# A change to a kernel

A Trainium2 kernel in Tile for eight cores. Each change is traced through the code before it is run; then its result is given, and at the end why.

## The inputs

From the reference program:

~~~python
kernel_name = 'mk_adj_ffn_d1_adj_r2_e0c368'
~~~

The reference program's inputs, by name, type and shape, before any split over the cores:

~~~text
x: bfloat16 [128, 64, 128]
adj: bfloat16 [64, 64]
L0_gnn_W1: bfloat16 [256, 128]
L0_gnn_b1: bfloat16 [256]
L0_gnn_g1: bfloat16 [256]
L0_gnn_be1: bfloat16 [256]
L0_gnn_W2: bfloat16 [128, 256]
L0_gnn_b2: bfloat16 [128]
L0_gnn_g2: bfloat16 [128]
L0_gnn_be2: bfloat16 [128]
L0_ffn_router_w: bfloat16 [8, 128]
L0_ffn_w1: bfloat16 [8, 341, 128]
L0_ffn_w2: bfloat16 [8, 128, 341]
L0_ffn_w3: bfloat16 [8, 341, 128]
~~~

## The kernel

This version passes the check below.

~~~python
import concourse.bass as bass
import concourse.tile as tile
from concourse import mybir
from concourse.libnrt import PhysicalAddress, fabric_of
from concourse.replica_groups import get_dma_mask_from_physical, logical_to_physical_core_id
BF = mybir.dt.bfloat16
F32 = mybir.dt.float32
AF = mybir.ActivationFunctionType
ALU = mybir.AluOpType
AX = mybir.AxisListType
ET = mybir.EngineType
EPS = 1e-5
TOK = 1024
NT = 8
E, H, C = 8, 341, 128
T, Q = 11, 31
NG = 2
KP = 124
NCH = NG * T
HU = 114
CAP = 64
def input_shard_spec():
    return {"x": (("core_a", "core_b", "hbm"), None, None)}
def kernel(tc, ins, outs):
    nc = tc.nc
    with (
        tc.sbuf_pool(name="const", bufs=1) as cp,
        tc.sbuf_pool(name="act", bufs=4) as wp,
        tc.psum_pool(name="ps", bufs=1) as pp,
        tc.manual_schedule(engines={ET.PE, ET.Activation, ET.DVE, ET.Pool, ET.SP}),
    ):
        body(tc, nc, ins, outs[0], cp, wp, pp)
def body(tc, nc, ins, out, cp, wp, pp):
    V, S, G, PE = nc.vector, nc.scalar, nc.gpsimd, nc.tensor
    group = [list(range(8))]
    def sb(shape, dt, name, pool=cp, **kw):
        return pool.tile(shape, dt, name=name, **kw)
    def psum(name, tag, dt):
        return pp.tile([128, 512 if dt is F32 else 1024], dt, name=name, tag=tag, bufs={"g": 6, "w": 1, "d": 1}[tag])
    def psg(name, dt=F32):
        return psum(name, "g", dt)
    def psw(name, dt=F32):
        return psum(name, "w", dt)
    def psd(name, dt=F32):
        return psum(name, "d", dt)
    x_tok = sb([128, NT, C], BF, "x_tok")
    adj = sb([128, 64], BF, "adj")
    xr = ins["x"].rearrange("b n c -> (b n) c").rearrange("(t p) c -> p t c", p=128)
    w1n = sb([128, 2, 128], BF, "w1n")
    w2n = sb([128, 256], BF, "w2n")
    rwn = sb([8, 128], BF, "rwn")
    bn = sb([128, 6], BF, "bn")
    nat = {nm: sb([KP, NG, T * C], BF, nm + "nat") for nm in ("w1", "w3")}
    nat["w2"] = sb([C, E, H], BF, "w2nat")
    for t in (0, 2):
        nc.sync.dma_start(out=x_tok[:, t:t + 2, :], in_=xr[:, t:t + 2, :])
    nc.sync.dma_start(out=w1n[:], in_=ins["L0_gnn_W1"].rearrange("(j p) c -> p j c", p=128))
    for t in (4, 6):
        nc.sync.dma_start(out=x_tok[:, t:t + 2, :], in_=xr[:, t:t + 2, :])
    nc.sync.dma_start(out=w2n[:], in_=ins["L0_gnn_W2"][:, :])
    nc.sync.dma_start(out=rwn[:], in_=ins["L0_ffn_router_w"][:, :])
    for nm in ("w1", "w3"):
        nc.sync.dma_start(
            out=nat[nm][:],
            in_=ins["L0_ffn_" + nm].rearrange("e h c -> (e h c)").rearrange("(g p f) -> p g f", g=NG, p=KP))
    rank = nc.sync.partition_id()
    epsc = sb([128, 1], F32, "epsc")
    V.memset(epsc[:], EPS)
    warm = sb([128, 1], F32, "warm")
    S.activation(warm[:], epsc[:], AF.Sqrt)
    ones_f = sb([128, 128], F32, "ones_f")
    id_f = sb([128, 128], F32, "id_f")
    id2 = sb([64, 2, 64], F32, "id2")
    a64 = sb([64, 2, 64], F32, "a64")
    mhalf = sb([128, 4], F32, "mhalf")
    V.memset(mhalf[:], -0.5)
    G.memset(ones_f[:], 1.0)
    G.affine_select(out=id_f[:], in_=ones_f[:], compare_op=ALU.is_equal, fill=0.0, base=0,
                    pattern=[[-1, 128]], channel_multiplier=1)
    G.dma_start(out=adj[:], in_=ins["adj"][:, :].unsqueeze(0).to_broadcast([2, 64, 64]))
    G.dma_start(out=bn[:, 0:2], in_=ins["L0_gnn_g1"].rearrange("(j p) -> p j", p=128))
    G.dma_start(out=bn[:, 2:4], in_=ins["L0_gnn_be1"].rearrange("(j p) -> p j", p=128))
    jmat = sb([128, 1], BF, "jmat")
    V.memset(jmat[:], 1.0 / C)
    ident = sb([128, 128], BF, "ident")
    V.tensor_copy(ident[:], id_f[:])
    offd = sb([128, 64], BF, "offd")
    for pb in (slice(0, 64), slice(64, 128)):
        V.tensor_scalar(offd[pb, :], id_f[pb, pb], -1.0, 1.0, ALU.mult, ALU.add)
    cmat = sb([128, 128], BF, "cmat")
    V.tensor_scalar(cmat[:], id_f[:], -1.0 / C, None, ALU.add)
    def keep_warm(ps, n):
        for _ in range(n):
            PE.matmul(ps[:, 0:128], lhsT=ident[:], rhs=ident[:], start=True, stop=True)
    idle0 = psw("idle0")
    keep_warm(idle0, 13)
    twice = lambda m: m.unsqueeze(1).to_broadcast([64, 2, 64])
    flat = lambda m: m.rearrange("p a b -> p (a b)")
    V.tensor_copy(id2[:], twice(id_f[0:64, 0:64]))
    dg = psg("dg")
    st = sb([128, NT, 6], F32, "st")
    mv = sb([128, NT, 2], F32, "mv")
    rstd = sb([128, NT], F32, "rstd")
    xTn = sb([128, 2, 512], BF, "xTn")
    w1T = sb([128, 256], BF, "w1T_gnn")
    w1c = sb([128, 256], BF, "w1c")
    w2T = sb([128, 264], BF, "w2T_gnn")
    gs = sb([128, NT, 256], BF, "gs")
    junk = sb([128, 64], F32, "junk")
    rsum = sb([128, 1], F32, "rsum")
    dinv = sb([128, 1], F32, "dinv")
    ahs = sb([64, 3, 64], F32, "ahs")
    V.memset(ahs[:], 0.0)
    ahT = sb([128, 128], BF, "ahT")
    def ln_stats(t):
        V.bn_stats(st[:, t, :], x_tok[:, t, :])
    def ln_aggr(t):
        V.bn_aggr(mv[:, t, :], st[:, t, :])
    def ln_sqrt(hf):
        sl = slice(4 * hf, 4 * hf + 4)
        S.activation(rstd[:, sl], mv[:, sl, 1], AF.Sqrt, bias=epsc[:, 0:1], scale=1.0)
    def ln_rec(hf):
        sl = slice(4 * hf, 4 * hf + 4)
        V.reciprocal(rstd[:, sl], rstd[:, sl])
    xT_ps = [psd("xT_ps0", BF), psg("xT_ps1", BF)]
    def x_trans(ts):
        for t in ts:
            PE.transpose(xT_ps[t // 4][:, t % 4 * 128:(t % 4 + 1) * 128], x_tok[:, t, :], ident[:])
    g_ps = {}
    def lin1(t):
        if t % 2 == 0:
            g_ps[t] = psg(f"g{t}")
        g = g_ps[t // 2 * 2][:, (t % 2) * 256:(t % 2) * 256 + 256]
        g_ps[t, 0] = g
        PE.matmul(g, lhsT=xTn[:, t // 4, (t % 4) * 128:(t % 4 + 1) * 128], rhs=w1c[:], start=True, stop=True)
    def lin1_out(t, eng):
        if eng is S:
            S.activation(gs[:, t, :], g_ps[t, 0], AF.Identity, scale=rstd[:, t:t + 1])
        else:
            eng.tensor_scalar(gs[:, t, :], g_ps[t, 0], rstd[:, t:t + 1], None, ALU.mult)
    x_trans(range(4))
    keep_warm(idle0, 1)
    wt_ps = psg("wt_ps", BF)
    for j in range(2):
        PE.transpose(wt_ps[:, j * 128:(j + 1) * 128], w1n[:, j, :], ident[:])
    keep_warm(idle0, 2)
    x_trans(range(4, 6))
    S.copy(xTn[:, 0, :], xT_ps[0][:, 0:512])
    for t in range(4):
        ln_stats(t)
    G.tensor_tensor(a64[:], twice(adj[0:64, :]), id2[:], ALU.add)
    upto = sb([128, 128], BF, "upto")
    iot = sb([128, CAP, 8], BF, "iot")
    G.affine_select(out=upto[:], in_=ones_f[:], compare_op=ALU.is_ge, fill=0.0, base=0,
                    pattern=[[1, 128]], channel_multiplier=-1)
    G.iota(iot[:], pattern=[[1, CAP], [0, 8]], base=1, channel_multiplier=0, allow_small_or_imprecise_dtypes=True)
    for t in range(4):
        ln_aggr(t)
    ln_sqrt(0)
    V.scalar_tensor_tensor(junk[:], adj[:], 1.0, offd[:], ALU.mult, ALU.mult, accum_out=rsum[:])
    PE.matmul(dg[:, 0:1], lhsT=flat(a64[:]), rhs=ones_f[0:64, 0:1], start=True, stop=True)
    S.copy(w1T[:], wt_ps[:, 0:256])
    S.activation(dinv[:], dg[:, 0:1], AF.Sqrt, bias=rsum[:, 0:1], scale=1.0)
    ln_stats(4)
    ln_rec(0)
    for t in (5, 6):
        ln_stats(t)
    w1c_ps = psg("w1c_ps")
    PE.matmul(w1c_ps[:, 0:256], lhsT=cmat[:], rhs=w1T[:], start=True, stop=True)
    S.copy(w1c[:], w1c_ps[:, 0:256])
    x_trans(range(6, 8))
    keep_warm(psg("idle1"), 2)
    V.reciprocal(dinv[:], dinv[:])
    V.tensor_scalar(ahs[:, 1, :], a64[:, 0, :], dinv[0:64, 0:1], None, ALU.mult)
    ln_stats(7)
    for t in range(4, 8):
        ln_aggr(t)
    for t in range(4):
        lin1(t)
    ahT_ps = psw("ahT_ps")
    for b in range(2):
        PE.matmul(ahT_ps[:, 64 * b:64 * b + 64], lhsT=flat(ahs[:, 1 - b:3 - b, :]), rhs=id_f[0:64, 0:64],
                  start=True, stop=True)
    S.copy(xTn[:, 1, :], xT_ps[1][:, 0:512])
    lin1_out(0, S)
    lin1_out(1, S)
    lin1_out(2, V)
    lin1_out(3, V)
    ln_sqrt(1)
    S.activation(ahT[:], ahT_ps[:, 0:128], AF.Identity, scale=dinv[:, 0:1])
    S.dma_start(out=nat["w2"][:], in_=ins["L0_ffn_w2"].rearrange("e c h -> c e h"))
    ln_rec(1)
    for t in range(4, 8):
        lin1(t)
    for j in range(2):
        PE.transpose(wt_ps[:, 256 + j * 128:256 + (j + 1) * 128], w2n[:, j * 128:(j + 1) * 128], ident[:])
    PE.transpose(wt_ps[:, 512:520], rwn[:], ident[0:8, 0:8])
    for t in range(4, 8):
        lin1_out(t, V if t == 6 else S)
    S.copy(w2T[:], wt_ps[:, 256:520])
    h_ps = [[None, None], [None, None]]
    st1 = sb([128, 2, 2, 6], F32, "st1")
    for nh in range(2):
        for j in range(2):
            p = psg(f"h{j}{nh}")
            for t in range(4):
                PE.matmul(p[:, t * 128:(t + 1) * 128], lhsT=gs[:, 4 * nh + t, j * 128:(j + 1) * 128], rhs=ahT[:],
                          start=True, stop=True)
            V.bn_stats(st1[:, j, nh, :], p[:])
            h_ps[j][nh] = p
    G.dma_start(out=bn[:, 4:5], in_=ins["L0_gnn_g2"].rearrange("(j p) -> p j", p=128))
    G.dma_start(out=bn[:, 5:6], in_=ins["L0_gnn_be2"].rearrange("(j p) -> p j", p=128))
    xT = sb([128, 2, 512], BF, "xT")
    def reorder(eng, dst, src, **kw):
        d = dst.rearrange("c (a b p) -> c a p b", a=2, b=2)
        s = src.rearrange("c (a p b) -> c a p b", a=2, b=2)
        if kw:
            eng.activation(d, s, AF.Identity, **kw)
        else:
            eng.copy(d, s)
    wT = {nm: sb([128, E, 3 * HU], BF, nm + "T") for nm in ("w1", "w3")}
    w2p = sb([C, E, 3 * HU], BF, "w2p")
    w2x = sb([HU, 3 * E, C], BF, "w2x")
    for m in (wT["w1"], wT["w3"], w2p):
        G.memset(m[:, :, H:], 0.0)
    def wtrans(nm, j0):
        ps = {0: psg, 16: psd, 8: psw}[j0](f"tp{nm}{j0}", BF)
        n = min(8, NCH - j0)
        for i in range(n):
            g, t = divmod(j0 + i, T)
            PE.transpose(ps[:, i * KP:(i + 1) * KP], nat[nm][:, g, t * C:(t + 1) * C], ident[0:KP, 0:KP])
        def evac(eng):
            for g in range(NG):
                a, b = max(j0, g * T), min(j0 + n, g * T + T)
                if a < b:
                    d = wT[nm][:, 4 * g:4 * g + 4, (a - g * T) * Q:(b - g * T) * Q]
                    (S.copy if eng is S else V.tensor_copy)(
                        d.rearrange("c e (t q) -> c t e q", q=Q),
                        ps[:, (a - j0) * KP:(b - j0) * KP].rearrange("c (t e q) -> c t e q", e=4, q=Q))
        return evac
    def w2_perm(e0, e1):
        G.tensor_copy(w2p[:, e0:e1, 0:H].rearrange("c e (t q) -> c e t q", q=Q),
                      nat["w2"][:, e0:e1, :].rearrange("c e (q t) -> c e t q", t=T))
    def w2_trans(b, ps, a=0, z=8):
        for i in range(a, z):
            e, k = divmod(8 * b + i, 3)
            PE.transpose(ps[0:HU, i * C:(i + 1) * C], w2p[:, e, k * HU:(k + 1) * HU], ident[:])
        def evac(eng, a=0, z=8):
            (S.copy if eng is S else V.tensor_copy)(
                w2x[:, 8 * b + a:8 * b + z, :].rearrange("p a b -> p (a b)"), ps[0:HU, a * C:z * C])
        return evac
    def exchange(src, n, name):
        rcv = sb([128, 8, n], F32, name)
        with tc.collective(replica_groups=group, shared_outs=[rcv[:]], sems=1, stream=name) as cc:
            inc = cc.remote_dma_broadcast_einops(rcv[:], src, remote_sem=cc.sems[0], repeat="R p f -> S p R f")
            cc.wait_inc(cc.sems[0], inc, acquire=[rcv[:]])
        return rcv
    G.tensor_copy(xT[:, 0, :].rearrange("c (a b p) -> c a p b", a=2, b=2),
                  xTn[:, 0, :].rearrange("c (a p b) -> c a p b", a=2, b=2))
    reorder(S, xT[:, 1, :], xTn[:, 1, :])
    rwc_ps = psw("rwc_ps")
    PE.matmul(rwc_ps[:, 0:8], lhsT=cmat[:], rhs=w2T[:, 256:264], start=True, stop=True)
    rwf = sb([128, 16], F32, "rwf")
    rwb = sb([128, 2, 16], BF, "rwb")
    S.copy(rwf[:, 0:8], rwc_ps[:, 0:8])
    r1 = exchange(st1[:].rearrange("p a b c -> p (a b c)"), 24, "bn1")
    G.tensor_copy(rwf[:, 8:16:2], rwf[:, 1:8:2])
    G.tensor_copy(rwf[:, 9:16:2], rwf[:, 0:8:2])
    wtrans("w1", 0)(S)
    ev = wtrans("w1", 16)
    ev1 = wtrans("w1", 8)
    ev1(S)
    ev(V)
    ev3 = [wtrans("w3", 0), wtrans("w3", 16), wtrans("w3", 8)]
    keep_warm(psg("idle3"), 8)
    bnf = sb([128, 6], F32, "bnf")
    V.tensor_copy(bnf[:], bn[:])
    V.tensor_copy(rwb[:, 0, :], rwf[:])
    V.tensor_tensor(rwb[:, 1, :], rwf[:], rwb[:, 0, :], ALU.subtract)
    cmg = sb([128, 128], F32, "cmg")
    rwg = sb([128, 16], F32, "rwg")
    G.tensor_scalar(cmg[:], cmat[:], bnf[:, 4:5], 1.0, ALU.mult, ALU.mult)
    G.tensor_scalar(rwg[:], rwf[:], bnf[:, 4:5], 1.0, ALU.mult, ALU.mult)
    w2_perm(0, 1)
    mv1 = sb([128, 2, 2], F32, "mv1")
    sd1 = sb([128, 2], F32, "sd1")
    rs1 = sb([128, 2], F32, "rs1")
    gm1 = sb([128, 2], F32, "gm1")
    bi1 = sb([128, 2], F32, "bi1")
    nbe1 = sb([128, 1], F32, "nbe1")
    V.tensor_scalar(nbe1[:], bnf[:, 3:4], -1.0, None, ALU.mult)
    for j in range(2):
        V.bn_aggr(mv1[:, j, :], r1[:, :, 12 * j:12 * j + 12])
    S.activation(sd1[:], mv1[:, :, 1], AF.Sqrt, bias=epsc[:, 0:1], scale=1.0)
    V.tensor_tensor(gm1[:], mv1[:, :, 0], bnf[:, 0:2], ALU.mult)
    V.scalar_tensor_tensor(bi1[:, 0:1], sd1[:, 0:1], bnf[:, 2:3], gm1[:, 0:1], ALU.mult, ALU.subtract)
    V.scalar_tensor_tensor(bi1[:, 1:2], sd1[:, 1:2], nbe1[:, 0:1], gm1[:, 1:2], ALU.mult, ALU.add)
    V.reciprocal(rs1[:], sd1[:])
    w2s = sb([128, 2, 128], BF, "w2s")
    for j in range(2):
        G.tensor_scalar(w2s[:, j, :], w2T[:, j * 128:(j + 1) * 128], rs1[:, j:j + 1], 1.0, ALU.mult, ALU.mult)
    w2_perm(1, 3)
    u = sb([128, 2, TOK], BF, "u")
    for nh in range(2):
        sl = slice(nh * 512, (nh + 1) * 512)
        S.activation(u[:, 0, sl], h_ps[0][nh][:], AF.Relu, bias=bi1[:, 0:1], scale=bnf[:, 0:1])
        V.tensor_scalar(u[:, 1, sl], h_ps[1][nh][:], bnf[:, 1:2], bi1[:, 1:2], ALU.mult, ALU.max)
    def reorder_v(dst, src):
        V.tensor_scalar(dst.rearrange("c (a b p) -> c a p b", a=2, b=2),
                        src.rearrange("c (a p b) -> c a p b", a=2, b=2), nml[:, 0:1], None, ALU.add)
    ob = sb([128, 2, 512], BF, "ob")
    st2 = sb([128, 2, 6], F32, "st2")
    mvl = sb([128, 2], F32, "mvl")
    nml = sb([128, 1], F32, "nml")
    o_ps = []
    for nh in range(2):
        p = psg(f"o{nh}")
        for j in range(2):
            PE.matmul(p[:], lhsT=w2s[:, j, :],
                      rhs=u[:, j, nh * 512:(nh + 1) * 512], start=(j == 0), stop=(j == 1))
        if nh == 0:
            ev3[1](V)
        V.bn_stats(st2[:, nh, :], p[:])
        o_ps.append(p)
    r2 = exchange(st2[:].rearrange("p a b -> p (a b)"), 12, "bn2")
    ev3[2](S)
    ev3[0](S)
    ev2 = [w2_trans(0, psg("tpw20", BF))]
    ev2[0](S, 0, 4)
    xm = [psg("xm0"), psw("xm1")]
    tile_of = lambda m, t: m[:, t // 4, (t % 4) * 128:(t % 4 + 1) * 128]
    def centred(hf, src, w, start):
        for i in range(4):
            PE.matmul(xm[hf][:, i * 128:(i + 1) * 128], lhsT=tile_of(src, 4 * hf + i), rhs=w,
                      start=start and i == 0, stop=False, skip_group_check=True)
    def logits(src, w, start):
        for i in range(8):
            for k in range(2):
                PE.matmul(lg[:, i * 8:(i + 1) * 8], lhsT=tile_of(src, i), rhs=w[:, k, i % 2 * 8:i % 2 * 8 + 8],
                          start=start and i == 0 and k == 0, stop=False, skip_group_check=True)
    for hf in range(2):
        centred(hf, xT, cmat[:], True)
    lg = psd("lg")
    logits(xT, rwb, True)
    idle2 = psg("idle2")
    keep_warm(idle2, 22)
    V.bn_aggr(mvl[:], st2[:].rearrange("p a b -> p (a b)"))
    V.tensor_scalar(nml[:], mvl[:, 0:1], -1.0, None, ALU.mult)
    reorder(S, ob[:, 0, :], o_ps[0][:], bias=nml[:, 0:1], scale=1.0)
    reorder_v(ob[:, 1, :], o_ps[1][:])
    w2_perm(3, 5)
    mv2 = sb([128, 2], F32, "mv2")
    sd2 = sb([128, 1], F32, "sd2")
    rs2 = sb([128, 1], F32, "rs2")
    s2 = sb([128, 1], F32, "s2")
    dmg = sb([128, 1], F32, "dmg")
    t2 = sb([128, 1], F32, "t2")
    t2b = sb([128, 1], BF, "t2b")
    cms = sb([128, 128], BF, "cms")
    rsf = sb([128, 16], F32, "rsf")
    rsb = sb([128, 2, 16], BF, "rsb")
    V.bn_aggr(mv2[:], r2[:].rearrange("p a b -> p (a b)"))
    ev2[0](S, 4, 8)
    S.activation(sd2[:], mv2[:, 1:2], AF.Sqrt, bias=epsc[:, 0:1], scale=1.0)
    zb = sb([128, 1], F32, "zb")
    S.activation(zb[:], sd2[:], AF.Silu, scale=0.0)
    V.scalar_tensor_tensor(dmg[:], mvl[:, 0:1], mv2[:, 0:1], bnf[:, 4:5], ALU.subtract, ALU.mult)
    V.reciprocal(rs2[:], sd2[:])
    V.tensor_scalar(cms[:], cmg[:], rs2[:, 0:1], None, ALU.mult)
    V.scalar_tensor_tensor(t2b[:], dmg[:], rs2[:, 0:1], bnf[:, 5:6], ALU.mult, ALU.add)
    V.tensor_scalar(rsf[:], rwg[:], rs2[:, 0:1], None, ALU.mult)
    V.tensor_copy(rsb[:, 0, :], rsf[:])
    V.tensor_tensor(rsb[:, 1, :], rsf[:], rsb[:, 0, :], ALU.subtract)
    w2_perm(5, 6)
    w2_perm(6, 8)
    ohl = sb([128, 2, 2, 128], BF, "ohl")
    G.memset(ohl[:], 0.0)
    V.scalar_tensor_tensor(t2[:], dmg[:], rs2[:, 0:1], bnf[:, 5:6], ALU.mult, ALU.add)
    V.tensor_tensor(s2[:], rs2[:], bnf[:, 4:5], ALU.mult)
    t2row = t2b[:, 0:1].to_broadcast([128, 128])
    def centred_t2(hf):
        PE.matmul(xm[hf][:].rearrange("p (t c) -> p t c", t=4), lhsT=t2row,
                  rhs=cmat[:].unsqueeze(1).to_broadcast([128, 4, 128]), start=False, stop=False, skip_group_check=True)
    centred(0, ob, cms[:], False)
    centred_t2(0)
    logits(ob, rsb, False)
    PE.matmul(lg[:, 0:64].rearrange("p (t e) -> p t e", e=16), lhsT=t2row,
              rhs=rwb[:, 0:1, :].to_broadcast([128, 4, 16]), start=False, stop=True, skip_group_check=True)
    centred_t2(1)
    centred(1, ob, cms[:], False)
    ones_b = sb([128, 1], BF, "ones_b")
    V.memset(ones_b[:], 1.0)
    m8 = sb([128, 8, 8], F32, "m8")
    mk = sb([128, 8, 8], BF, "mk")
    posm = sb([128, 8, 8], BF, "posm")
    flag = sb([1, 1], mybir.dt.int32, "flag")
    lgv = lg[:, 0:64].rearrange("p (t e) -> p t e", e=8)
    bc = lambda a: a.to_broadcast([128, 8, 8])
    sqj = sb([128, 128], BF, "sqj")
    ss = [sb([128, 4], F32, f"ss{h}") for h in range(2)]
    rs = sb([128, 8], F32, "rs")
    rr = sb([128, 8], F32, "rr")
    xh = sb([128, NT, 128], BF, "xh")
    def sumsq(hf, ts=range(4)):
        for t in ts:
            S.activation(sqj[:], xm[hf][:, t * 128:(t + 1) * 128], AF.Square, accum_out=ss[hf][:, t:t + 1])
    def rstd2(hf):
        sl = slice(4 * hf, 4 * hf + 4)
        V.tensor_scalar(rs[:, sl], ss[hf][:], 1.0 / C, EPS, ALU.mult, ALU.add)
        for a in (4 * hf, 4 * hf + 2) if hf == 0 else ():
            G.tensor_tensor(rr[:, a:a + 2], rs[:, a:a + 2], mhalf[:, 0:2], ALU.pow)
        if hf == 1:
            G.tensor_tensor(rr[:, sl], rs[:, sl], mhalf[:], ALU.pow)
    sumsq(0)
    sumsq(1)
    for t in range(8):
        V.max(m8[:, t, :], lgv[:, t, :])
    rstd2(0)
    V.tensor_tensor(mk[:], lgv, bc(m8[:, :, 1:2]), ALU.is_ge)
    ev2.append(w2_trans(1, psg("tpw21", BF), 0, 4))
    pos = psg("pos")
    PE.matmul(pos[:, 0:64], lhsT=upto[:], rhs=mk[:].rearrange("p t e -> p (t e)"), start=True, stop=True)
    PE.matmul(lg[0:1, 128:192], lhsT=ones_b[:], rhs=mk[:].rearrange("p t e -> p (t e)"), start=True, stop=True)
    keep_warm(idle2, 4)
    ev22 = w2_trans(2, psg("tpw22", BF))
    ev2[1](V, 0, 4)
    V.tensor_tensor(posm[:], pos[:, 0:64].rearrange("p (t e) -> p t e", e=8), mk[:], ALU.mult)
    def xhat(t, eng):
        src = xm[t // 4][:, (t % 4) * 128:(t % 4 + 1) * 128]
        if eng is S:
            S.activation(xh[:, t, :], src, AF.Identity, scale=rr[:, t:t + 1])
        else:
            V.tensor_scalar(xh[:, t, :], src, rr[:, t:t + 1], None, ALU.mult)
    oh = sb([128, NT, CAP, 8], BF, "oh")
    xs = [sb([128, 4, 2, 4, CAP], BF, f"xs{h}") for h in range(2)]
    def onehot(eng, t, dst):
        eng.tensor_tensor(dst, iot[:], posm[:, t:t + 1, :].to_broadcast([128, CAP, 8]), ALU.is_equal)
    def to_slots(t, m, dst, eng, nm):
        p = psg(f"{nm}{t}")
        PE.matmul(p[:], lhsT=xh[:, t, :], rhs=m.rearrange("p k i -> p (k i)"), start=True, stop=True)
        def evac(e=eng, a0=0, a1=4):
            (S.copy if e is S else V.tensor_copy)(
                dst[:, a0:a1, (t % 4) // 2, t % 2::2, :], p[:].rearrange("c (k a i) -> c a i k", a=4, i=2)[:, a0:a1])
        return evac
    dd, th, den, ex, em, em2 = (sb([128, 8, 8], F32, n) for n in ("dd", "th", "den", "ex", "em", "em2"))
    gt = sb([128, 8, 8], BF, "gt")
    s12 = sb([128, 8, 1], F32, "s12")
    def gates_a():
        V.tensor_tensor(dd[:], lgv, bc(m8[:, :, 0:1]), ALU.subtract)
    def gates_b(step):
        if step == 0:
            V.tensor_tensor(dd[:], dd[:], bc(rr[:].unsqueeze(2)), ALU.mult)
        if step == 1:
            S.activation(th[:], dd[:], AF.Tanh, bias=zb[:, 0:1], scale=0.5)
    def gates_c(step):
        if step == 0:
            G.tensor_scalar(den[:], th[:], -1.0, 1.0, ALU.mult, ALU.add)
            V.reciprocal(den[:], den[:])
            G.tensor_scalar(ex[:], th[:], 1.0, 1.0, ALU.add, ALU.mult)
            G.tensor_tensor(ex[:], ex[:], den[:], ALU.mult)
            G.tensor_tensor(em[:], ex[:], mk[:], ALU.mult)
        if step == 1:
            V.scalar_tensor_tensor(em2[:], ex[:], 1e-9, em[:], ALU.mult, ALU.add)
        if step == 2:
            V.tensor_reduce(s12[:, :, 0], em2[:], AX.X, ALU.add)
        if step == 3:
            V.reciprocal(s12[:], s12[:])
            G.tensor_tensor(gt[:], em[:], bc(s12[:]), ALU.mult)
    def gated(eng, t, dst, m):
        eng.tensor_tensor(dst, m.rearrange("p k i -> p i k"), gt[:, t, :].unsqueeze(2).to_broadcast([128, 8, CAP]), ALU.mult)
    ohT = sb([128, NT, 4, 128], BF, "ohT")
    def from_slots(t0, ms, dst, eng, nm):
        p = psg(f"{nm}{t0}", BF)
        for i, m in enumerate(ms):
            for a in range(4):
                PE.transpose(p[:, (4 * i + a) * 128:(4 * i + a + 1) * 128],
                             m[:, 2 * a:2 * a + 2, :].rearrange("p i k -> p (i k)"), ident[:])
        copy = S.copy if eng is S else V.tensor_copy
        if t0 == 4:
            for i, copy in enumerate((S.copy, V.tensor_copy)):
                copy(dst[:, i].rearrange("p a k -> p (a k)"), p[:, i * 512:(i + 1) * 512])
            return
        if t0 < 4:
            copy(dst.rearrange("p t a k -> p (t a k)"), p[:])
            return
        v = p[:].rearrange("p (t a k) -> p t a k", t=2, a=4)
        copy(dst[:, :, 0:3, :], v[:, :, 0:3, :])
        for k in range(2):
            ps = slice(64 * k, 64 * k + 64)
            V.tensor_copy(ohl[ps, :, k, :], v[ps, :, 3, :])
    x1T = sb([128, 2, 512], BF, "x1T")
    def resid(hf):
        G.tensor_scalar(x1T[:, hf, :], ob[:, hf, :], s2[:, 0:1], t2[:, 0:1], ALU.mult, ALU.add)
        G.tensor_tensor(x1T[:, hf, :], x1T[:, hf, :], xT[:, hf, :], ALU.add)
    def up(src, n, nm, split=False):
        s = sb([HU, 512], BF, "s", wp, bufs=6)
        h = sb([HU, 512], BF, "h", wp, bufs=8)
        parts = (slice(0, 1), slice(1, 2)) if split else (slice(0, 2),)
        w = 512 // len(parts)
        ps = []
        for j, ss_ in enumerate(parts):
            ps.append((psg(f"p1_{nm}_{n}_{j}"), psg(f"p3_{nm}_{n}_{j}")))
            for p, nw in zip(ps[j], ("w1", "w3")):
                for i in range(2):
                    e, k = divmod(2 * n + i, 3)
                    x = src[:, e // 2, ss_, 1:3, :] if e % 2 else src[:, e // 2, ss_, 0:4:3, :]
                    PE.matmul(p[0:HU, i * w // 2:(i + 1) * w // 2].rearrange("p (s x k) -> p s x k", x=2, k=CAP),
                              lhsT=wT[nw][:, e, k * HU:(k + 1) * HU], rhs=x, start=True, stop=True)
        def cut(j, c):
            return s[:, c], h[:, c], ps[j][0][0:HU, c.start - j * w:c.stop - j * w], \
                ps[j][1][0:HU, c.start - j * w:c.stop - j * w]
        def act(c=slice(0, 512)):
            s_, _, p1, _ = cut(c.start // w, c)
            S.activation(s_, p1, AF.Silu)
        def fin(c=slice(0, 512)):
            s_, h_, _, p3 = cut(c.start // w, c)
            V.tensor_tensor(h_, p3, s_, ALU.mult)
        return h, act, fin
    def down(yb, h, n, split=False):
        for i in range(2):
            e, k = divmod(2 * n + i, 3)
            for s in range(2):
                bank, o = (yb[s], e % 2 * 128) if isinstance(yb, list) else (yb, (e % 2 * 2 + s) * 128)
                PE.matmul(bank[:, o:o + 128], lhsT=h[:, (2 * s + i if split else 2 * i + s) * 128:][:, 0:128],
                          rhs=w2x[:, 2 * n + i, :], start=(e % 2 == 0 and k == 0 and (s == 0 or isinstance(yb, list))),
                          stop=(k == 2), skip_group_check=True)
    def up_pair(n, sp):
        s = sb([HU, 512], BF, "s", wp, bufs=6)
        h = sb([HU, 512], BF, "h", wp, bufs=8)
        p1, p3 = (psg(f"{p}_q{sp}_{n}") for p in ("p1", "p3"))
        for p, nw in ((p1, "w1"), (p3, "w3")):
            for i in range(4):
                e, k = divmod(4 * n + i, 3)
                x = xs[1][:, e // 2, sp, 1:3, :] if e % 2 else xs[1][:, e // 2, sp, 0:4:3, :]
                PE.matmul(p[0:HU, i * 128:(i + 1) * 128].rearrange("p (x k) -> p x k", x=2),
                          lhsT=wT[nw][:, e, k * HU:(k + 1) * HU], rhs=x, start=True, stop=True)
        def act(c=slice(0, 512)):
            S.activation(s[:, c], p1[0:HU, c], AF.Silu)
        def fin(c=slice(0, 512)):
            V.tensor_tensor(h[:, c], p3[0:HU, c], s[:, c], ALU.mult)
        return h, act, fin
    def down_pair(banks, h, n):
        for i in range(4):
            e, k = divmod(4 * n + i, 3)
            bank, o, first = banks(e)
            PE.matmul(bank[:, o:o + 128], lhsT=h[:, i * 128:(i + 1) * 128], rhs=w2x[:, 4 * n + i, :],
                      start=first and k == 0, stop=(k == 2), skip_group_check=True)
    Y = [sb([128, 4, 2, 2, 128], BF, f"Y{h}") for h in range(2)]
    def y_half(eng, dst, src):
        (S.copy if eng is S else V.tensor_copy)(dst, src)
    Yl = sb([128, 2, 128], BF, "Yl")
    def combine_last(bank, o, t):
        for k in range(2):
            PE.matmul(bank[:, o:o + 128], lhsT=ohl[:, t - 6, k, :], rhs=Yl[:, (t + k) % 2, :],
                      start=False, stop=k == 1, skip_group_check=True)
    def y_out(a, yb):
        yt = sb([128, 2, 2, 128], BF, "yt", wp, bufs=3)
        S.copy(yt[:].rearrange("p e s c -> p (e s c)"), yb[:])
        nc.sync.dma_start(out=Y[0][0:64, a], in_=yt[0:64])
        for x in range(2):
            nc.sync.dma_start(out=Y[0][64:128, a, x], in_=yt[64:128, 1 - x])
    def y_out_pair(sp, yb, a, n, eng=V, parts=(0, 1)):
        v = yb[:, 0:n * 256].rearrange("p (a e c) -> p a e c", a=n, e=2)
        if 0 in parts:
            S.copy(Y[1][0:64, a:a + n, :, sp, :], v[0:64])
        for x in range(2) if 1 in parts else ():
            (S.copy if eng is S else V.tensor_copy)(Y[1][64:128, a:a + n, x, sp, :], v[64:128, :, 1 - x])
    def combine(bank, o, t, src, eps_, first, last):
        for a in eps_:
            PE.matmul(bank[:, o:o + 128], lhsT=ohT[:, t, a, :], rhs=src[:, a, t % 2, (t % 4) // 2, :],
                      start=first and a == eps_[0], stop=False, skip_group_check=True)
        if last:
            PE.matmul(bank[:, o:o + 128], lhsT=tile_of(x1T, t), rhs=ident[:], start=False, stop=t < 6,
                      skip_group_check=True)
    def overflow(hf):
        def own(shape, dt, name):
            return sb(shape, dt, f"{name}_o{hf}")
        p1, p3 = (psg(f"{n}_o{hf}") for n in ("p1", "p3"))
        psb = psw(f"psb_o{hf}", BF)
        xhT, gsm, gT, tsel, esel, gTd, gB, s, h = (
            own([128, 512], BF, "xhT"), own([128, 4, 8], BF, "gsm"), own([32, 128], BF, "gT"),
            own([32, 4], F32, "tsel"), own([32, 8], BF, "esel"), own([32, 4, 128], BF, "gTd"),
            own([HU, 512], BF, "gB"), own([HU, 512], BF, "s"), own([HU, 512], BF, "h"))
        for t in range(4):
            PE.transpose(psb[:, t * 128:(t + 1) * 128], xh[:, 4 * hf + t, :], ident[:])
        S.copy(xhT[:], psb[:, 0:512])
        V.scalar_tensor_tensor(gsm[:], posm[:, 4 * hf:4 * hf + 4, :], float(CAP), gt[:, 4 * hf:4 * hf + 4, :], ALU.is_gt,
                               ALU.mult)
        PE.transpose(psb[0:32, 512:640], gsm[:].rearrange("p t e -> p (t e)"), ident[:])
        V.tensor_copy(gT[:], psb[0:32, 512:640])
        idv = id_f[0:32, 0:32].rearrange("p (t e) -> p t e", e=8)
        V.tensor_reduce(tsel[:], idv, AX.X, ALU.add)
        for i in range(2):
            V.tensor_tensor(esel[:, i::2], idv[:, 0, i::2], idv[:, 2, i::2], ALU.add)
            for t in (1, 3):
                V.tensor_tensor(esel[:, i::2], esel[:, i::2], idv[:, t, 1 - i::2], ALU.add)
        V.tensor_tensor(gTd[:], gT[:].unsqueeze(1).to_broadcast([32, 4, 128]),
                        tsel[:].unsqueeze(2).to_broadcast([32, 4, 128]), ALU.mult)
        acc = psw(f"acc_o{hf}")
        for e in range(E):
            PE.matmul(p3[0:HU, :], lhsT=esel[:, e:e + 1].to_broadcast([32, HU]),
                      rhs=gTd[:].rearrange("p t k -> p (t k)"), start=True, stop=True)
            S.copy(gB[:], p3[0:HU, :])
            for k in range(3):
                ks = slice(k * HU, (k + 1) * HU)
                PE.matmul(p1[0:HU, :], lhsT=wT["w1"][:, e, ks], rhs=xhT[:], start=True, stop=True)
                PE.matmul(p3[0:HU, :], lhsT=wT["w3"][:, e, ks], rhs=xhT[:], start=True, stop=True)
                S.activation(s[:], p1[0:HU, :], AF.Silu)
                V.tensor_tensor(h[:], p3[0:HU, :], s[:], ALU.mult)
                V.tensor_tensor(h[:], h[:], gB[:], ALU.mult)
                PE.matmul(acc[:], lhsT=w2x[:, 3 * e + k, :], rhs=h[:], start=e == 0 and k == 0,
                          stop=e == E - 1 and k == 2)
        V.tensor_tensor(x1T[:, hf, :], x1T[:, hf, :], acc[:], ALU.add)
    yo = [sb([128, 512], BF, f"yo{hf}") for hf in range(2)]
    gath = sb([128, 8, 2, 512], BF, "gath")
    rank0 = lambda arm: arm.logical - arm.logical % 8
    orow = out.rearrange("b n c -> (b n) c").rearrange("(r h a p b) c -> h a p r (b c)", r=8, h=2, a=2, b=2)
    def evac(hf, o, n, bank, eng=S):
        (S.copy if eng is S else V.tensor_copy)(yo[hf][:, o:o + n], bank[:, 0:n])
    def send(cc, pieces):
        for arm in tc.SwitchCoreId([ET.Pool], n=128):
            r = arm.logical % 8
            dst = PhysicalAddress.from_phys(logical_to_physical_core_id(rank0(arm)))
            for k, hf, a, ps in pieces:
                cs = slice(a * 256, (a + 1) * 256)
                g = gath[ps, :, hf, cs]
                if r == 0:
                    if k == 0:
                        cc.wait_entry_barrier(synchronizes=[gath[:]])
                    cc.wait_inc(cc.sems[k], sum(
                        get_dma_mask_from_physical(logical_to_physical_core_id(arm.logical + q),
                                                   arm.pa.phys).bit_count() for q in range(1, 8)), acquire=[g])
                else:
                    cc.remote_dma(g[:, r, :], yo[hf][ps, cs], remote_sem=cc.sems[k], pid=dst.pnc, routing_id=dst.rid,
                                  dma_engine_mask=get_dma_mask_from_physical(arm.pa.phys, dst.phys))
        with tc.If(rank == 0):
            for hf, a in sorted({p[1:3] for p in pieces}):
                nc.sync.dma_start(out=orow[hf, a][:, 0:1, :], in_=yo[hf][:, a * 256:(a + 1) * 256].unsqueeze(1))
            for _, hf, a, ps in pieces:
                nc.sync.dma_start(out=orow[hf, a][ps, 1:8, :], in_=gath[ps, 1:8, hf, a * 256:(a + 1) * 256])
    ND = 12
    IF0, IF1 = 14, 16
    NQ = 6
    def moe(cc):
        hs, fv = {}, []
        yb = {}
        def banks(sp):
            def of(e):
                a = e // 2
                if (sp, a) == (1, 3):
                    return yb[sp, e], 0, True
                return yb[sp, a // 2], (a % 2 * 2 + e % 2) * 128, e % 4 == 0
            return of
        def downs(n):
            if n < ND:
                a = n // 3
                if n % 3 == 0:
                    yb[a] = (psd, psw)[a % 2](f"y0{a}")
                down(yb[a], hs.pop(n), n, split=n == 0)
                if n % 3 == 2:
                    y_out(a, yb[a])
                return
            sp, k = divmod(n - ND, NQ)
            if k % 3 == 0:
                yb[sp, k // 3] = (psd, psw)[k // 3](f"y1{sp}{k // 3}")
            if (sp, k) == (1, 4):
                for e in (6, 7):
                    yb[1, e] = psg(f"y1{e}")
            down_pair(banks(sp), hs.pop(n), k)
            if k % 3 == 2 and (sp, k) != (1, 5):
                y_out_pair(sp, yb[sp, k // 3], k // 3 * 2, 2, parts=(0, 1) if sp == 0 else (0,))
        def spread(n):
            if n == 0:
                evs[3](S, 1, 4)
                gates_a()
                gates_b(0)
            if n == 2:
                gates_b(1)
                gates_c(0)
            if n in (1, 2, 3, 4):
                xhat(n + 3, S)
            if n == 2:
                ev2.append(w2_trans(1, psg("tpw21b", BF), 4, 8))
            if n == 3:
                ev2[2](S, 4, 8)
                gates_c(1)
            if n == 4:
                gates_c(2)
            if n == 7:
                for t in range(4, 8):
                    gated(G, t, oh_g[:, t], oh[:, t])
                resid(1)
            if n in (3, 4, 5, 6):
                onehot(V, n + 1, oh[:, n + 1])
            if n == 4:
                gates_c(3)
                for t in range(4):
                    gated(G, t, oh_g[:, t], oh[:, t])
            if n == 5:
                ev22(V, 0, 4)
            if n == 6:
                ev22(V, 4, 8)
            if n in (6, 7, 8, 9):
                to_slots(n - 2, oh[:, n - 2], xs[1], S, "d")()
            if n in (10, 12, 15, 17):
                t0 = {10: 0, 12: 2, 15: 4, 17: 6}[n]
                from_slots(t0, [oh_g[:, t0], oh_g[:, t0 + 1]], ohT[:, t0:t0 + 2], V if n in (10, 15) else S, "t")
            if n == 8:
                fv.append(nc.values_load(flag[0:1, 0:1], engines=[ET.PE, ET.Activation, ET.DVE],
                                         min_val=1, max_val=128,
                                         skip_runtime_bounds_check_because="the number of a 128-token tile's tokens"))
            if n in (IF0, IF1):
                with tc.If(fv[0] > CAP):
                    overflow((IF0, IF1).index(n))
            if n == 18:
                bank = psg("yt0")
                for t in range(4):
                    combine(bank, t * 128, t, Y[0], range(4), t == 0, True)
                evac(0, 0, 512, bank)
                send(cc, [(a, 0, a, slice(0, 128)) for a in range(2)])
            if n == 21:
                bank = psg("yt1a")
                for t in (4, 5):
                    combine(bank, t % 2 * 128, t, Y[1], range(4), t == 4, True)
                evac(1, 0, 256, bank)
                send(cc, [(2, 1, 0, slice(0, 128))])
        for n in range(2 * ND):
            if n < ND:
                h, act, fin = up(xs[0], n, "0", split=n == 0)
            else:
                h, act, fin = up_pair((n - ND) % NQ, (n - ND) // NQ)
            hs[n] = h
            for c in (slice(0, 256), slice(256, 512)) if n in (0, 2 * ND - 1) else (slice(0, 512),):
                act(c)
                fin(c)
            spread(n)
            if n >= 2:
                downs(n - 2)
        y_out_pair(1, yb[1, 0], 0, 2, S, (1,))
        downs(2 * ND - 2)
        y_out_pair(1, yb[1, 1], 2, 1)
        last = [psg("yt6"), psg("yt7")]
        downs(2 * ND - 1)
        for t in (6, 7):
            combine(last[t - 6], 0, t, Y[1], (0, 1), True, True)
        for t in (6, 7):
            combine(last[t - 6], 0, t, Y[1], (2,), False, False)
        for e in (6, 7):
            (S.copy, V.tensor_copy)[e - 6](Yl[:, e - 6, :], yb[1, e][:, 0:128])
        for t in (6, 7):
            combine_last(last[t - 6], 0, t)
            evac(1, 256 + (t - 6) * 128, 128, last[t - 6], (S, V)[t - 6])
        send(cc, [(3 + k, 1, 1, slice(64 * k, 64 * k + 64)) for k in range(2)])
    oh_g = sb([128, NT, 8, CAP], BF, "oh_g")
    for t in range(4):
        xhat(t, S)
    for t in range(4):
        onehot(V, t, oh[:, t])
        if t == 0:
            rstd2(1)
    evs = [to_slots(t, oh[:, t], xs[0], S, "d") for t in range(4)]
    for t in range(4):
        evs[t](S if t < 2 else V, 0, 1)
    evs[0](S, 1, 4)
    evs[1](S, 1, 4)
    evs[2](V, 1, 4)
    V.tensor_reduce(flag[:], lg[0:1, 128:192], AX.X, ALU.max)
    resid(0)
    with tc.collective(replica_groups=group, shared_outs=[gath[:]], sems=6, stream="out") as cc:
        moe(cc)
~~~

## The check

Each version is built for the chip and then run in the instruction-level simulator with its race detector on. The run must end, and the outputs must be finite and agree with the reference within bounds. A version can fail by a data race, a semaphore race, a deadlock, NaN or inf, wrong values, a read of memory that it has not written, or a refusal by the build. The simulator fills memory that was never written with NaN and refuses most reads of bytes that still belong to an earlier tile. Tile gives a tile its slot at its first write; tiles of one tag take their slots in the order in which the code first writes them, while other ready work may be reordered; a deadlock over slots is found when the kernel is built. The race detector takes semaphore waits and drains, with what follows from them, as order. Queue order serves between TensorE's matmuls and transposes, except in the row-tile case below; on another engine it does not order a compute instruction's write after an earlier compute instruction's read, whatever the distance. It also counts as data races, when nothing orders them, two engines on one PSUM bank and 32-partition quadrant, reads included; two matmuls from different row tiles of one tiling mode into one bank and quadrant; and two Pool instructions in which different Q7 cores both read or both write the same 16 partitions, the cores being counted from each operand's start partition. A wait on an engine's compute instruction covers its earlier compute instructions. Most reads of SBUF or PSUM bytes last written under another tensor's name are refused, padding included.

## Change 1, to the kernel above

~~~diff
--- before.py
+++ after.py
@@ -492,46 +492,14 @@
     def resid(hf):
         G.tensor_scalar(x1T[:, hf, :], ob[:, hf, :], s2[:, 0:1], t2[:, 0:1], ALU.mult, ALU.add)
         G.tensor_tensor(x1T[:, hf, :], x1T[:, hf, :], xT[:, hf, :], ALU.add)
-    def up(src, n, nm, split=False):
+    def up(q, n):
         s = sb([HU, 512], BF, "s", wp, bufs=6)
         h = sb([HU, 512], BF, "h", wp, bufs=8)
-        parts = (slice(0, 1), slice(1, 2)) if split else (slice(0, 2),)
-        w = 512 // len(parts)
-        ps = []
-        for j, ss_ in enumerate(parts):
-            ps.append((psg(f"p1_{nm}_{n}_{j}"), psg(f"p3_{nm}_{n}_{j}")))
-            for p, nw in zip(ps[j], ("w1", "w3")):
-                for i in range(2):
-                    e, k = divmod(2 * n + i, 3)
-                    x = src[:, e // 2, ss_, 1:3, :] if e % 2 else src[:, e // 2, ss_, 0:4:3, :]
-                    PE.matmul(p[0:HU, i * w // 2:(i + 1) * w // 2].rearrange("p (s x k) -> p s x k", x=2, k=CAP),
-                              lhsT=wT[nw][:, e, k * HU:(k + 1) * HU], rhs=x, start=True, stop=True)
-        def cut(j, c):
-            return s[:, c], h[:, c], ps[j][0][0:HU, c.start - j * w:c.stop - j * w], \
-                ps[j][1][0:HU, c.start - j * w:c.stop - j * w]
-        def act(c=slice(0, 512)):
-            s_, _, p1, _ = cut(c.start // w, c)
-            S.activation(s_, p1, AF.Silu)
-        def fin(c=slice(0, 512)):
-            s_, h_, _, p3 = cut(c.start // w, c)
-            V.tensor_tensor(h_, p3, s_, ALU.mult)
-        return h, act, fin
-    def down(yb, h, n, split=False):
-        for i in range(2):
-            e, k = divmod(2 * n + i, 3)
-            for s in range(2):
-                bank, o = (yb[s], e % 2 * 128) if isinstance(yb, list) else (yb, (e % 2 * 2 + s) * 128)
-                PE.matmul(bank[:, o:o + 128], lhsT=h[:, (2 * s + i if split else 2 * i + s) * 128:][:, 0:128],
-                          rhs=w2x[:, 2 * n + i, :], start=(e % 2 == 0 and k == 0 and (s == 0 or isinstance(yb, list))),
-                          stop=(k == 2), skip_group_check=True)
-    def up_pair(n, sp):
-        s = sb([HU, 512], BF, "s", wp, bufs=6)
-        h = sb([HU, 512], BF, "h", wp, bufs=8)
-        p1, p3 = (psg(f"{p}_q{sp}_{n}") for p in ("p1", "p3"))
+        p1, p3 = (psg(f"{p}_q{q}_{n}") for p in ("p1", "p3"))
         for p, nw in ((p1, "w1"), (p3, "w3")):
             for i in range(4):
                 e, k = divmod(4 * n + i, 3)
-                x = xs[1][:, e // 2, sp, 1:3, :] if e % 2 else xs[1][:, e // 2, sp, 0:4:3, :]
+                x = xs[q // 2][:, e // 2, q % 2, 1:3, :] if e % 2 else xs[q // 2][:, e // 2, q % 2, 0:4:3, :]
                 PE.matmul(p[0:HU, i * 128:(i + 1) * 128].rearrange("p (x k) -> p x k", x=2),
                           lhsT=wT[nw][:, e, k * HU:(k + 1) * HU], rhs=x, start=True, stop=True)
         def act(c=slice(0, 512)):
@@ -539,7 +507,7 @@
         def fin(c=slice(0, 512)):
             V.tensor_tensor(h[:, c], p3[0:HU, c], s[:, c], ALU.mult)
         return h, act, fin
-    def down_pair(banks, h, n):
+    def down(banks, h, n):
         for i in range(4):
             e, k = divmod(4 * n + i, 3)
             bank, o, first = banks(e)
@@ -553,13 +521,13 @@
         for k in range(2):
             PE.matmul(bank[:, o:o + 128], lhsT=ohl[:, t - 6, k, :], rhs=Yl[:, (t + k) % 2, :],
                       start=False, stop=k == 1, skip_group_check=True)
-    def y_out(a, yb):
+    def y_out(sp, yb, a):
         yt = sb([128, 2, 2, 128], BF, "yt", wp, bufs=3)
-        S.copy(yt[:].rearrange("p e s c -> p (e s c)"), yb[:])
-        nc.sync.dma_start(out=Y[0][0:64, a], in_=yt[0:64])
+        S.copy(yt[:].rearrange("p a e c -> p (a e c)"), yb[:])
+        nc.sync.dma_start(out=Y[0][0:64, a:a + 2, :, sp, :], in_=yt[0:64])
         for x in range(2):
-            nc.sync.dma_start(out=Y[0][64:128, a, x], in_=yt[64:128, 1 - x])
-    def y_out_pair(sp, yb, a, n, eng=V, parts=(0, 1)):
+            nc.sync.dma_start(out=Y[0][64:128, a:a + 2, x, sp, :], in_=yt[64:128, :, 1 - x])
+    def y_out1(sp, yb, a, n, eng=V, parts=(0, 1)):
         v = yb[:, 0:n * 256].rearrange("p (a e c) -> p a e c", a=n, e=2)
         if 0 in parts:
             S.copy(Y[1][0:64, a:a + n, :, sp, :], v[0:64])
@@ -638,42 +606,40 @@
                 nc.sync.dma_start(out=orow[hf, a][:, 0:1, :], in_=yo[hf][:, a * 256:(a + 1) * 256].unsqueeze(1))
             for _, hf, a, ps in pieces:
                 nc.sync.dma_start(out=orow[hf, a][ps, 1:8, :], in_=gath[ps, 1:8, hf, a * 256:(a + 1) * 256])
-    ND = 12
     IF0, IF1 = 14, 16
-    NQ = 6
+    ND = 6
     def moe(cc):
         hs, fv = {}, []
         yb = {}
-        def banks(sp):
+        def banks(q):
             def of(e):
                 a = e // 2
-                if (sp, a) == (1, 3):
-                    return yb[sp, e], 0, True
-                return yb[sp, a // 2], (a % 2 * 2 + e % 2) * 128, e % 4 == 0
+                if (q, a) == (3, 3):
+                    return yb[q, e], 0, True
+                return yb[q, a // 2], (a % 2 * 2 + e % 2) * 128, e % 4 == 0
             return of
         def downs(n):
-            if n < ND:
-                a = n // 3
-                if n % 3 == 0:
-                    yb[a] = (psd, psw)[a % 2](f"y0{a}")
-                down(yb[a], hs.pop(n), n, split=n == 0)
-                if n % 3 == 2:
-                    y_out(a, yb[a])
-                return
-            sp, k = divmod(n - ND, NQ)
+            q, k = divmod(n, ND)
             if k % 3 == 0:
-                yb[sp, k // 3] = (psd, psw)[k // 3](f"y1{sp}{k // 3}")
-            if (sp, k) == (1, 4):
+                yb[q, k // 3] = (psd, psw)[k // 3](f"y{q}{k // 3}")
+            if (q, k) == (3, 4):
                 for e in (6, 7):
-                    yb[1, e] = psg(f"y1{e}")
-            down_pair(banks(sp), hs.pop(n), k)
-            if k % 3 == 2 and (sp, k) != (1, 5):
-                y_out_pair(sp, yb[sp, k // 3], k // 3 * 2, 2, parts=(0, 1) if sp == 0 else (0,))
+                    yb[q, e] = psg(f"y{q}_{e}")
+            down(banks(q), hs.pop(n), k)
+            if k % 3 == 2 and q < 2:
+                y_out(q, yb[q, k // 3], k // 3 * 2)
+            if k % 3 == 2 and q > 1 and (q, k) != (3, 5):
+                y_out1(q - 2, yb[q, k // 3], k // 3 * 2, 2, parts=(0, 1) if q == 2 else (0,))
         def spread(n):
             if n == 0:
-                evs[3](S, 1, 4)
                 gates_a()
                 gates_b(0)
+                for t in (2, 3):
+                    onehot(V, t, oh[:, t])
+            if n in (0, 1):
+                xhat(n + 2, S)
+            if n in (2, 3):
+                to_slots(n, oh[:, n], xs[0], S, "d")()
             if n == 2:
                 gates_b(1)
                 gates_c(0)
@@ -682,16 +648,17 @@
             if n == 2:
                 ev2.append(w2_trans(1, psg("tpw21b", BF), 4, 8))
             if n == 3:
-                ev2[2](S, 4, 8)
+                ev2[2](V, 4, 8)
                 gates_c(1)
             if n == 4:
                 gates_c(2)
-            if n == 7:
+            if n == 9:
                 for t in range(4, 8):
                     gated(G, t, oh_g[:, t], oh[:, t])
                 resid(1)
-            if n in (3, 4, 5, 6):
-                onehot(V, n + 1, oh[:, n + 1])
+            if n in (3, 4, 7, 8):
+                t = {3: 4, 4: 5, 7: 6, 8: 7}[n]
+                onehot(V, t, oh[:, t])
             if n == 4:
                 gates_c(3)
                 for t in range(4):
@@ -700,8 +667,9 @@
                 ev22(V, 0, 4)
             if n == 6:
                 ev22(V, 4, 8)
-            if n in (6, 7, 8, 9):
-                to_slots(n - 2, oh[:, n - 2], xs[1], S, "d")()
+            if n in (6, 8, 11, 13):
+                t = {6: 4, 8: 5, 11: 6, 13: 7}[n]
+                to_slots(t, oh[:, t], xs[1], S, "d")()
             if n in (10, 12, 15, 17):
                 t0 = {10: 0, 12: 2, 15: 4, 17: 6}[n]
                 from_slots(t0, [oh_g[:, t0], oh_g[:, t0 + 1]], ohT[:, t0:t0 + 2], V if n in (10, 15) else S, "t")
@@ -724,46 +692,42 @@
                     combine(bank, t % 2 * 128, t, Y[1], range(4), t == 4, True)
                 evac(1, 0, 256, bank)
                 send(cc, [(2, 1, 0, slice(0, 128))])
-        for n in range(2 * ND):
-            if n < ND:
-                h, act, fin = up(xs[0], n, "0", split=n == 0)
-            else:
-                h, act, fin = up_pair((n - ND) % NQ, (n - ND) // NQ)
+        NN = 4 * ND
+        for n in range(NN):
+            h, act, fin = up(*divmod(n, ND))
             hs[n] = h
-            for c in (slice(0, 256), slice(256, 512)) if n in (0, 2 * ND - 1) else (slice(0, 512),):
+            for c in (slice(0, 256), slice(256, 512)) if n == NN - 1 else (slice(0, 512),):
                 act(c)
                 fin(c)
             spread(n)
             if n >= 2:
                 downs(n - 2)
-        y_out_pair(1, yb[1, 0], 0, 2, S, (1,))
-        downs(2 * ND - 2)
-        y_out_pair(1, yb[1, 1], 2, 1)
+        y_out1(1, yb[3, 0], 0, 2, S, (1,))
+        downs(NN - 2)
+        y_out1(1, yb[3, 1], 2, 1)
         last = [psg("yt6"), psg("yt7")]
-        downs(2 * ND - 1)
+        downs(NN - 1)
         for t in (6, 7):
             combine(last[t - 6], 0, t, Y[1], (0, 1), True, True)
         for t in (6, 7):
             combine(last[t - 6], 0, t, Y[1], (2,), False, False)
         for e in (6, 7):
-            (S.copy, V.tensor_copy)[e - 6](Yl[:, e - 6, :], yb[1, e][:, 0:128])
+            (S.copy, V.tensor_copy)[e - 6](Yl[:, e - 6, :], yb[3, e][:, 0:128])
         for t in (6, 7):
             combine_last(last[t - 6], 0, t)
             evac(1, 256 + (t - 6) * 128, 128, last[t - 6], (S, V)[t - 6])
         send(cc, [(3 + k, 1, 1, slice(64 * k, 64 * k + 64)) for k in range(2)])
     oh_g = sb([128, NT, 8, CAP], BF, "oh_g")
-    for t in range(4):
+    for t in range(2):
         xhat(t, S)
-    for t in range(4):
+    for t in range(2):
         onehot(V, t, oh[:, t])
-        if t == 0:
-            rstd2(1)
-    evs = [to_slots(t, oh[:, t], xs[0], S, "d") for t in range(4)]
-    for t in range(4):
-        evs[t](S if t < 2 else V, 0, 1)
+    rstd2(1)
+    evs = [to_slots(t, oh[:, t], xs[0], S, "d") for t in range(2)]
+    for t in range(2):
+        evs[t](S, 0, 1)
     evs[0](S, 1, 4)
-    evs[1](S, 1, 4)
-    evs[2](V, 1, 4)
+    evs[1](V, 1, 4)
     V.tensor_reduce(flag[:], lg[0:1, 128:192], AX.X, ALU.max)
     resid(0)
     with tc.collective(replica_groups=group, shared_outs=[gath[:]], sems=6, stream="out") as cc:
~~~

### Trace

1. The diff, in order.
   - `up(src, n, nm, split)` and `down` go. `up_pair` and `down_pair` take their names with a quarter index `q`, reading `xs[q // 2][..., q % 2, ...]`. They use two "g" banks per step and rings `s` (6) and `h` (8).
   - `y_out(sp, yb, a)` now moves two expert pairs for one `sp` through `yt` into `Y[0]`. `y_out_pair` becomes `y_out1`.
   - `ND` becomes 6 and `banks`/`downs` run over four quarters, on tags "d" and "w", with two "g" banks at the end.
   - `spread` moves `xhat` 2 and 3, `onehot` 2, 3, 6 and 7, `to_slots` 2 to 7, and `gated` 4..7 with `resid(1)`. `ev2[2]` moves to V.
   - The loop runs `NN = 24` steps. The prologue prepares only tiles 0 and 1.

2. Does each quarter read slots already written? `to_slots` writes `dst[:, a0:a1, (t % 4) // 2, t % 2::2, :]`, so `sp` 0 of `xs[0]` is tiles 0 and 1. `evs[0]` and `evs[1]` each cover `0:1` and `1:4` before the loop, so q=0 (n 0..5) is complete. Quarter 1 starts at n=6 and needs tiles 2 and 3, filled at n=2 and 3. Quarter 2 starts at n=12 and needs tiles 4 and 5, filled at n=6 and 8. Quarter 3 starts at n=18 and needs tiles 6 and 7, filled at n=11 and 13. Every fill precedes its reader in the text.

3. Do the fills have their operands? For tile 2, `xhat(2)` and `onehot(V, 2, ...)` are at n=0, the matmul at n=2. For tile 3: `xhat` at n=1, `onehot` at n=0, use at n=3. `xhat(n + 3)` gives tiles 4, 5, 6, 7 at n=1, 2, 3, 4. `onehot` gives them at 3, 4, 7, 8, before uses at 6, 8, 11, 13. `rr` columns 4..7 come from `rstd2(1)`, ahead of the loop, as `gates_b(0)` also needs. Nothing is read unwritten here.

4. The faster march through `w2x` is the sharper question: `down` now reads columns `4 * n + i`, so q=0 consumes all 24 within six steps.
   - `downs(0)` and `downs(1)` (n=2, 3) read 0..7, written by `ev2[0]` in two calls before the loop.
   - `downs(2)` (n=4) reads 8..11, from `ev2[1](V, 0, 4)` before the loop.
   - `downs(3)` (n=5) reads 12..15, transposed at n=2 and written by `ev2[2](V, 4, 8)` at n=3.
   - `downs(4)` (n=6) reads 16..19, from `ev22(V, 0, 4)` at n=5.
   - `downs(5)` (n=7) reads 20..23, from `ev22(V, 4, 8)` at n=6.
   Each closes, the tightest by one step. `wT` is whole before the loop: the six `wtrans` evacuations are all issued.

5. Can the "g" tag run out? Six banks. Because `xhat(3)` now waits until n=1, `xm0` stays live into the loop; `tpw22` stays until n=6. At `up(0)` the live set is at most xm0, tpw22, d0, d1, p1, p3: six. d0 and d1 are evacuated before the loop, so `up(1)` finds their banks freed by earlier instructions. At n=2 the set is tpw22, p1, p3, d2, tpw21b (`xm0` ended at n=1). At n=3 it is tpw22, tpw21b, p1, p3, d3: five. `tpw22` was already passed by more than six later "g" tiles in the kernel above, so the slots are not a fixed rotation. No release lies behind a write that needs it.

6. Tags "d" and "w" have one bank each. `lg` has its last reads in the flag reduction and `gates_a` at n=0; `y00` is first written at n=2. `xm1` has its last read in `xhat(7)` at n=4; `y01` comes at `downs(3)`, n=5. After that each bank is evacuated at k=2 or k=5 before the next quarter reuses it. `overflow(0)` at n=14 takes "w" after `downs(11)` and its `y_out` at n=13. `overflow(1)` at n=16 takes it before `downs(15)` at n=17. No circular wait.

7. Accumulation flags: `banks(q)` starts a bank only at `e % 4 == 0`, k=0. The other three experts use disjoint columns with start False. By the Trainium skill's PSUM page a first matmul clears the written bits of the whole bank in its quadrants, so those columns overwrite on first touch and then add. Their M is 128, covering every quadrant.

8. Is the layout of `Y[0]` right? The bank offset `(a % 2 * 2 + e % 2) * 128` is (a, e, c), matching `yt` as "p a e c". Rows 0:64 of an even expert are the even tile (index 0), and of an odd expert the odd tile (index 1), so `Y[0][0:64, a:a+2, :, sp, :]` takes e as the tile parity. Rows 64:128 are the other tile, hence `1 - x`. `combine` reads `src[:, a, t % 2, (t % 4) // 2, :]`, with `sp` in the last index. Shapes are 64x2x2x128 on both sides and 64x2x128 for the others. In the destination the a and e steps are 512 and 256 elements, so they join into one dimension of 4. DMA moves SBUF to SBUF; PSUM is read by `S.copy`. Values land as intended.

9. Later readers. `gated` 0..3 at n=4 follows `gates_c(3)` and `oh` 0..3. `gated` 4..7 at n=9 follows `onehot` 7 at n=8, and `from_slots` reads it at 15 and 17. `resid(1)` at n=9 precedes `overflow(1)` at 16. `Y[0]` is finished by `downs(11)` at n=13; `combine` runs at 18. `Y[1]`, `sp` 0 is finished by `downs(17)` at n=19; `combine` of tiles 4 and 5 runs at 21.

10. The tail: q=3, k=4 is n=22, which allocates `yb[3, 6]` and `yb[3, 7]`. `downs(22)` finishes expert 5 (chunk 17), then `y_out1(1, yb[3, 1], 2, 1)` reads its 256 columns. `downs(23)` finishes 6 and 7, and `Yl` reads `yb[3, e]`. Keys agree throughout. Semaphores of the exchange and `send` pieces are untouched.

11. New engine choices: `evs[1](V, 1, 4)` and `ev2[2](V, 4, 8)` read PSUM and write bf16 SBUF, legal for VectorE. They touch banks that PE finished earlier, and Tile orders those by its semaphores. Pool operands still start at partition 0, so cores keep their partitions.

12. No fault was found. The riskiest new access is `downs(4)` reading `w2x` 16..19 at n=6, closed by `ev22(V, 0, 4)` at n=5. The delayed release of `xm0` is next, closed by the count of six. The forecast is a pass, with some doubt left for slot behaviour in the build.

Verdict before the run: it passes the check (chance of passing: 86 in 100).

### Result

The version passed the check.

## Why change 1 passed

A near version read memory that it had not written, or went out of bounds:

~~~text
concourse.bass_interp.WorkerFailure: Worker process crashed during simulation: 1 (exit code 1), 2 (exit code 1), 3 (exit code 1), 4 (exit code 1), 5 (exit code 1), 6 (exit code 1), 7 (exit code 1), 8 (exit code 1)
Worker 1 raised RuntimeError: Attempt to read data for sbuf tensor oh_605 (id: 89) accessed memory that's uninitialized
(The other workers' errors are in this exception's `raised`, and on stderr.)
~~~

From that version to this one:

~~~diff
--- before.py
+++ after.py
@@ -653,5 +653,5 @@
             if n == 4:
                 gates_c(2)
-            if n == 8:
+            if n == 9:
                 for t in range(4, 8):
                     gated(G, t, oh_g[:, t], oh[:, t])
~~~

The place that decides is the pair of blocks in `spread` around `oh[:, 7]`. The change moves `onehot(V, t, oh[:, t])` for t = 7 from n = 6 to n = 8. That block stands below the block that calls `gated(G, t, oh_g[:, t], oh[:, t])` for t in 4..7.

In the near version that call sits at `if n == 8`. In that same pass through `spread`, `gated` for tile 7 is therefore issued before `onehot` for tile 7. Tile builds dependencies from accesses in code order, so the read has no earlier writer to wait for. The message agrees: tensor `oh_605` "accessed memory that's uninitialized". It does not name the tile. By the code the bytes are those of `oh[:, 7]`, since tiles 4, 5 and 6 are written at n = 3, 4 and 7.

Here `if n == 9` puts `gated` one trip after the write, so a read-after-write dependency exists. The result is still early enough: `from_slots` first reads `oh_g` 4 and 5 at n = 15, and 6 and 7 at n = 17. The deciding rule is in the code, order within one call of `spread`, with the message naming the tensor.

On a chip. No chip run of this version is shown, and a pass in the simulator leaves that open.

The trace in hindsight. The forecast was right. Step 9 decided it: "`gated` 4..7 at n=9 follows `onehot` 7 at n=8". It did not add that, within `spread`, `gated` stands above `onehot`, so n = 8 would have been too early; step 12 ranked `w2x` and `xm0` as riskier.

Step 1 is false in listing "`to_slots` 2 to 7" as moved: tile 4 stays at n = 6. Step 7 is false in "starts a bank only at `e % 4 == 0`, k=0": for (q, a) == (3, 3), `banks` returns True for experts 6 and 7, each starting its own "g" bank.

The pass settles step 12's doubt about slots in the build.

To carry over. When a producer is moved to a later trip of a software-pipelined loop, compare it with each consumer both by trip number and, where the trips are equal, by the order of the blocks inside the trip.
